# A change to a kernel

A Trainium2 kernel in Tile. Each change is traced through the code before it is run; then its result is given, and at the end why.

## The inputs

The reference program's inputs, by name, type and shape:

~~~text
x: float32 [8, 256, 256]
ctx_2048: float32 [8, 77, 512]
mask_BxS2_ik0: int32 [8, 77]
g_xattn: float32 [2]
g_ffn: float32 [2]
L0_xattn_b: float32 [1]
L0_ffn_gate_w: float32 [64, 256]
L0_ffn_gate_bias: float32 [64]
L0_ffn_Wg: float32 [64, 176, 256]
L0_ffn_Wu: float32 [64, 176, 256]
L0_ffn_Wd: float32 [64, 256, 176]
L0_ffn_Sg: float32 [352, 256]
L0_ffn_Su: float32 [352, 256]
L0_ffn_Sd: float32 [256, 352]
L1_xattn_w_qkv: float32 [768, 256]
L1_xattn_w_proj: float32 [256, 256]
L1_xattn_b_proj: float32 [256]
L1_ffn_norm_w: float32 [256]
L1_ffn_w1: float32 [1024, 256]
L1_ffn_w3: float32 [1024, 256]
L1_ffn_w2: float32 [256, 1024]
L1_ffn_gate_w: float32 [8, 256]
L1_ffn_a1: float32 [8, 16, 256]
L1_ffn_b1: float32 [8, 1024, 16]
L1_ffn_a3: float32 [8, 16, 256]
L1_ffn_b3: float32 [8, 1024, 16]
L1_ffn_a2: float32 [8, 16, 1024]
L1_ffn_b2: float32 [8, 256, 16]
~~~

## The kernel

This version passes the check below. Parts that the changes do not touch are left out, as marked.

~~~python
import numpy as np
from contextlib import ExitStack
import concourse.bass as bass
import concourse.tile as tile
from concourse import mybir
from concourse.masks import make_identity
from concourse._compat import with_exitstack
F32 = mybir.dt.float32
F32R = mybir.dt.float32r
BF = mybir.dt.bfloat16
F16 = mybir.dt.float16
I32 = mybir.dt.int32
# ... lines 13 to 15 left out
PSUM = bass.MemoryType.PSUM
P = 128
B, S, D = 8, 256, 256
T = B * S
NT = T // P
KC = 77
KP = 78
E, EI, TOPK = 64, 176, 8
# ... lines 24 to 34 stand in the diff
    return ap.to_broadcast(shape)
class K:
    pass
def consts(k):
# ... lines 39 to 48 left out
    k.iota = cp.tile([P, NSP + U], F16, name="iota")
    nc.gpsimd.iota(k.iota, pattern=[[1, NSP + U]], base=0, channel_multiplier=0,
                   allow_small_or_imprecise_dtypes=True)
    k.tokid = cp.tile([P, NT], F32, name="tokid")
    nc.gpsimd.iota(k.tokid, pattern=[[P, NT]], base=0, channel_multiplier=1,
# ... lines 54 to 59 left out
    nc.sync.dma_start(g[:, 0:2], k.gx.partition_broadcast(P))
    nc.sync.dma_start(g[:, 2:4], k.gf.partition_broadcast(P))
    k.tg = cp.tile([P, 4], F32, name="tg")
    nc.scalar.activation(k.tg, g, AF.Tanh)
    k.bb = cp.tile([P, 1], F32, name="bb")
    nc.sync.dma_start(k.bb, k.b0.partition_broadcast(P))
def lnstats(k, xt, pool, n=2):
    nc = k.nc
    st = pool.tile([P, n, 6], F32, name="lnst")
# ... lines 69 to 74 left out
    nc.vector.tensor_scalar(ve, mv[:, :, 1], 1e-5, None, ALU.add)
# ... lines 76 to 78 left out
def phase1(k, tc):
    nc = k.nc
    with ExitStack() as ctx:
        wp = ctx.enter_context(tc.tile_pool(name="p1w", bufs=1))
# ... lines 83 to 88 stand in the diff
        psT = ctx.enter_context(tc.tile_pool(name="psT", bufs=1, space=PSUM))
        mski = wp.tile([1, B, KC], I32, name="mski")
        mskb = wp.tile([1, B, 4, KC], BF, name="mskb")
# ... lines 92 to 99 left out
        def xload(a, b):
            nc.sync.dma_start(k.x1[:, 2 * a:2 * b, :], k.x[a * S:b * S, :].rearrange("(n p) d -> p n d", p=P))
# ... lines 102 to 104 left out
        nc.scalar.dma_start(vst, k.v)
        xload(1, 3)
        consts(k)
# ... lines 108 to 114 stand in the diff
                js = slice(32 * j, 32 * j + 32)
                nc.scalar.copy(kbd[b][js, :, j, :], kst[js, b])
            nc.gpsimd.memset(vaug[b][:, :, 32:33], 1.0)
            nc.gpsimd.tensor_copy(vaug[b][:, :, 0:32], vst[:, b].rearrange("q (h d) -> q h d", h=8))
        for j in range(2):
            nc.vector.tensor_scalar(mskb[:, :, j, :], mski, 1.0, 1e30, ALU.subtract, ALU.mult)
# ... lines 121 to 127 left out
        st = {}
        def rows(b, nm, scale):
            xt = k.x1[:, 2 * b:2 * b + 2, :]
            mv, rs = lnstats(k, xt, sp)
            if scale:
                nc.vector.tensor_scalar(rs, rs, scale, None, ALU.mult)
            h = bp.tile([P, 2, D], F32, name=nm)
            if not scale and b < HB:
                for j in range(2):
                    nc.gpsimd.tensor_scalar(h[:, j, :], xt[:, j, :], mv[:, j, 0:1], rs[:, j:j + 1], ALU.subtract, ALU.mult)
                return h
            nb = sp.tile([P, 2], F32, name="nb")
            nc.vector.scalar_tensor_tensor(nb, mv[:, :, 0], -1.0, rs, ALU.mult, ALU.mult)
            for j in range(2):
                nc.scalar.activation(h[:, j, :], xt[:, j, :], AF.Identity, bias=nb[:, j:j + 1], scale=rs[:, j:j + 1])
            return h
        def turn(h, dst):
            tp = psT.tile([P, 2, S], F32, name="tp")
            for c in range(2):
                for j in range(2):
                    nc.tensor.transpose(tp[:, c, j * P:(j + 1) * P], h[:, j, c * P:(c + 1) * P], k.identf)
            nc.scalar.copy(dst, tp)
# ... lines 150 to 156 left out
        def scores(u):
            b, j = u // 2, u % 2
            qT = st['qT', b]
            sps = psS.tile([P, 2, 512], F32, name="sps")
            for c in range(2):
                nc.tensor.matmul(sps[:, c, 0:308], k.onesb[0:1, :],
                                 mskb[0:1, b, :, :].rearrange("p a b -> p (a b)"), start=True, stop=False)
                nc.tensor.matmul(sps[:, c, 0:308], qT[:, c, j * P:(j + 1) * P],
                                 kbd[b][:, c].rearrange("p a q -> p (a q)"), start=False, stop=True)
            sv = sps[:, :, 0:308].rearrange("p c (h q) -> p c h q", h=4)
            nm = sp.tile([P, 2, 4], F32, name="nm")
            nc.vector.tensor_reduce(nm, sv, AX.X, ALU.max, negate=True)
            nc.vector.tensor_scalar(nm, nm, k.bb, k.bb, ALU.subtract, ALU.add)
# ... lines 170 to 173 left out
        def turn_p(u):
            ee = st.pop(('ee', u))
            st['p', u] = []
            for g in range(2):
                pt = psP.tile([KC, 4, P], F32, name=f"pt{g}")
                for hh in range(4):
                    nc.tensor.transpose(pt[:, hh, :], ee[:, 4 * g + hh, :], k.identf)
                pts = bp.tile([KC, 4, P], F32, name=f"pts{g}")
                (nc.vector.tensor_copy if g and u < PU else nc.scalar.copy)(pts, pt)
# ... lines 183 to 199 left out
        def r2(b):
            lg = psT.tile([P, 2, E], F32, name="tp")
# ... lines 202 to 206 left out
            nc.scalar.activation(sl, lg, AF.Exp, scale=-1.0)
            nc.vector.tensor_scalar(sl, sl, 1.0, None, ALU.add)
            nc.vector.reciprocal(sl, sl)
        def s0(q):
            scr = scq[:, q % 2]
            sf = bp.tile([P, 4, E], F32, name="sf", bufs=1)
            nc.vector.tensor_tensor(sf, scr, gbias.unsqueeze(1).to_broadcast([P, 4, E]), ALU.add)
# ... lines 214 to 230 left out
            nc.vector.tensor_tensor(gsx[:, :, 0:8], M1.rearrange("p (t g) o -> p t (g o)", t=4),
                                    m1.rearrange("p (t g) o -> p t (g o)", t=4), ALU.add)
            st['sf'] = sf
        def s1(q):
# ... lines 235 to 243 left out
            nc.vector.tensor_tensor(mk.rearrange("p t (g a) -> p (t g) a", a=8),
                                    sf.rearrange("p t (g a) -> p (t g) a", a=8),
                                    gm.rearrange("p t g -> p (t g)").unsqueeze(2).to_broadcast([P, 32, 8]), ALU.mult)
            nc.vector.tensor_scalar(mk, mk, 0.0, None, ALU.add)
            st['mk'] = mk
        def s2(q):
# ... lines 250 to 258 left out
            rk = psT.tile([P, 4, E], F32, name="tp")
            for j in range(4):
# ... lines 261 to 263 left out
                nc.vector.tensor_tensor(cum[:, t + 1, :], cum[:, t, :], selb[:, t, :], ALU.add)
            nc.scalar.copy(k.rank[:, 4 * q:4 * q + 4, :], rk)
        def s3(q):
            ws = bp.tile([P, 4, E], F32, name="ws", bufs=1)
            nc.vector.tensor_tensor(ws, k.sel[:, 4 * q:4 * q + 4, :], scq[:, q % 2], ALU.mult)
            den = sp.tile([P, 4], F32, name="den")
            nc.vector.tensor_reduce(den, ws, AX.X, ALU.add)
            nc.vector.tensor_scalar(den, den, 1e-20, None, ALU.add)
            nc.vector.reciprocal(den, den)
            nc.vector.tensor_scalar(den, den, 2.5, k.tg[:, 2:3], ALU.mult, ALU.mult)
            w = bp.tile([P, 4, E], F32, name="w", bufs=1)
            nc.vector.tensor_tensor(w, ws, den.unsqueeze(2).to_broadcast([P, 4, E]), ALU.mult)
            nc.sync.dma_start(k.hd[q * 512:(q + 1) * 512, D:].rearrange("(n p) e -> p n e", p=P), w)
# ... lines 277 to 283 stand in the diff
            if n % 2 == 0 and b + 1 < B:
                q0(b + 1)
                operands(b + 1)
            if 1 <= n <= NT:
                turn_p(n - 1)
            if 2 <= n <= NT + 1:
# ... lines 290 to 292 left out
            for lag, f in ((4, r0), (5, r1), (6, r2)):
                if n >= lag and (n - lag) % 2 == 0 and (n - lag) // 2 < B:
                    f((n - lag) // 2)
# ... lines 296 to 334 stand in the diff
        sp = ctx.enter_context(tc.tile_pool(name="ds", bufs=1))
        op = ctx.enter_context(tc.tile_pool(name="do", bufs=3))
        tp = ctx.enter_context(tc.tile_pool(name="dt", bufs=1))
# ... lines 338 to 343 stand in the diff
        nbi = sp.tile([P, E], I32, name="nbi")
        nc.vector.tensor_scalar(nbi, cnt, 127.0, None, ALU.add)
# ... lines 346 to 350 left out
        nc.vector.tensor_tensor_scan(inc, k.ones64, nbf, 0.0, ALU.mult, ALU.add)
        bs = sp.tile([P, E], F32, name="bs")
        nc.vector.tensor_tensor(bs, inc, nbf, ALU.subtract)
        nc.vector.tensor_scalar(bs, bs, 128.0, 1.0 + U * P, ALU.mult, ALU.add)
        hf = sp.tile([P, NT, 8, 2], F16, name="hf")
        lf = sp.tile([P, NT, 8, 2], F16, name="lf")
        ip = ps.tile([P, NSP], F32, name="ip")
        io = k.iota.rearrange("p (c d) -> p c d", d=2)
        for q in range(4):
            qs = slice(4 * q, 4 * q + 4)
            pe = k.pe[:, qs]
            nc.vector.tensor_tensor(pe, k.rank[:, qs], bs.unsqueeze(1).to_broadcast([P, 4, E]), ALU.add)
            nc.vector.tensor_tensor(pe, pe, k.sel[:, qs], ALU.mult)
            for t in range(4 * q, 4 * q + 4):
                nc.vector.max(k.v8[:, t, :], k.pe[:, t, :])
            nc.vector.tensor_scalar(k.posi[:, qs], k.v8[:, qs], -1.0, None, ALU.add)
            hi = op.tile([P, 4, 8], I32, name="hi")
            lo = op.tile([P, 4, 8], I32, name="lo")
            nc.vector.tensor_single_scalar(hi, k.posi[:, qs], 7, ALU.arith_shift_right)
            nc.vector.tensor_single_scalar(lo, k.posi[:, qs], 127, ALU.bitwise_and)
            nc.vector.tensor_copy(hf[:, qs], hi.unsqueeze(3).to_broadcast([P, 4, 8, 2]))
            nc.vector.tensor_copy(lf[:, qs], lo.unsqueeze(3).to_broadcast([P, 4, 8, 2]))
            for t in range(4 * q, 4 * q + 4):
                a = op.tile([P, 8, NSP], F16, name="oa")
                nc.vector.tensor_tensor(a.rearrange("p j (c d) -> p j c d", d=2),
                                        io[:, U // 2:].unsqueeze(1).to_broadcast([P, 8, NSP // 2, 2]),
                                        hf[:, t].unsqueeze(2).to_broadcast([P, 8, NSP // 2, 2]), ALU.is_equal)
                o = op.tile([P, 8, P], F16, name="ob")
                nc.vector.tensor_tensor(o.rearrange("p j (c d) -> p j c d", d=2),
                                        io[:, 0:P // 2].unsqueeze(1).to_broadcast([P, 8, P // 2, 2]),
# ... lines 381 to 391 stand in the diff
        nc.vector.tensor_single_scalar(k.nit, tot[:, 1:2], 2, ALU.arith_shift_right)
        nc.vector.tensor_single_scalar(tot[:, 1:2], k.nit, 2, ALU.arith_shift_left)
        nc.vector.tensor_tensor(tot[:, 1:2], tot[:, 1:2], tot[:, 0:1], ALU.subtract)
        nc.vector.tensor_copy(k.nb, nbi[0:1, :])
        nc.vector.tensor_tensor(k.nb[:, E - 1:E], nbi[0:1, E - 1:E], tot[:, 1:2], ALU.add)
# ... lines 397 to 401 left out
def expert_parts(x, j):
# ... lines 403 to 405 left out
    return slice(0, P if j < 2 else EH), slice(a, a + n), slice(o + a, o + a + n)
def experts(k, tc):
    nc = k.nc
    with ExitStack() as ctx:
# ... lines 410 to 419 stand in the diff
        sg = s.tile([P, EI], F32, name="sg")
        hm = s.tile([P, EI], F32, name="hm")
# ... lines 422 to 424 left out
        tp = p.tile([P, 2, P], F32, name="tp")
        gu = [p.tile([P, 2 * EI], F32, name=f"gu{i}") for i in range(3)]
        hp = p.tile([EH, 2, P], F32, name="hp")
        yp = p.tile([P, D], F32, name="yp")
        z = s.tile([P, D], F32, name="z")
        nc.gpsimd.memset(z, 0.0)
# ... lines 431 to 437 stand in the diff
        sx = [tc.alloc_semaphore(f"e_x{i}") for i in range(U)]
        sy = [tc.alloc_semaphore(f"e_y{i}") for i in range(2)]
# ... lines 440 to 443 left out
        def counter(e, c):
            v = e.alloc_register("slot")
            e.reg_mov(v, c)
            return v, lambda: e.reg_add(v, v, 1)
        def nest(e, first, rest, end=None, second=None, only=None):
            n = {}
            def load(x):
                r = [e.alloc_register(f"n{x + i}") for i in range(8)]
                e.reg_load(r, k.nb[0:1, x:x + 8])
                for i in range(8):
                    n[x + i] = e.snap(r[i], donate=True, min_val=1, max_val=T // P + U - 1)
# ... lines 455 to 477 left out
        with tc.tile_critical(), nc.Block() as block:
            @block.sync
            def _(e):
                for x in range(RL, E):
                    if x >= RL + 2:
                        e.wait_ge(S["wv"], x - RL - 1)
                    for (o, i), q in zip(expert_load(k, x), (sgu, swd)):
                        e.dma_start(o, i).then_inc(q[x % RL], 16)
                n = e.value_load(k.nit[0:1, 0:1], min_val=1, max_val=NIT)
                with e.If(n < NIT):
                    c = e.alloc_register("zeroed")
                    e.reg_mov(c, 0)
                    with e.Fori(n, NIT, 1) as t:
                        e.reg_add(c, c, 16)
                        e.dma_start(k.yd[bass.ds(t * U * P + U * P, U * P), :].rearrange("(n p) d -> p n d", p=P),
                                    z.unsqueeze(1).to_broadcast([P, U, D])).then_inc(S["sz"], 16)
                    e.wait_ge(S["sz"], c)
                    e.sem_inc(S["js"], 1)
            @block.gpsimd
            def _(e):
# ... lines 498 to 504 stand in the diff
                    e.sem_inc(S["gx"], 1)
                def store(row, h, c):
# ... lines 507 to 513 stand in the diff
                e.tensor_copy(ix, k.idx[:, 0:U]).then_inc(S["ix"], 1)
                e.wait_ge(S["ix"], 1)
                for u in range(U):
# ... lines 517 to 519 left out
                with e.Fori(0, n, 1) as t:
                    c = e.snap(t * 16 + 16)
                    for u in range(U):
                        if u < U - 1:
                            ready(u + 1, c)
                        e.tensor_copy(ix[:, u:u + 1], k.idx[:, bass.ds(t * U + U + u, 1)]).then_inc(S["ix"], 1)
                        e.wait_ge(S["ix"], t * U + u + 2)
                        if u == 1:
                            stored(1, c)
                            store(t * U * P, 0, t * U + 5)
                        if u == 3:
                            stored(0, c)
                            store(t * U * P + 2 * P, 1, t * U + 7)
                        e.wait_ge(S["vc"], t * U + u + 3)
                        e.sem_inc(S["jp"], 1)
                        gather(u)
                    ready(0, c + 16)
                for u in range(1, U):
                    ready(u, n * 16 + 16)
                stored(1, n * 16 + 16)
                store(n * U * P, 0, n * U + 5)
                store(n * U * P + 2 * P, 1, n * U + 7)
# ... lines 542 to 544 left out
            def _(e):
                begin(e, "p")
                v, step = counter(e, 4)
                def rows():
                    for c in range(2):
                        i = e.transpose(tp[:, c, :], xs[:, c * P:(c + 1) * P], k.identf)
                    i.then_inc(S["pt"], 1)
                def hidden():
                    e.wait_ge(S["vm"], v)
                    for c in range(2):
                        i = e.transpose(hp[:, c, :], hm[:, c * EH:(c + 1) * EH], k.identf)
                    i.then_inc(S["ph"], 1)
                def down(x):
                    h = [wh[x % RH][0:EH, 4 * EI + c * D:4 * EI + (c + 1) * D] for c in range(2)]
                    l = [wl[x % RH][0:EH, 4 * EI + c * D:4 * EI + (c + 1) * D] for c in range(2)]
                    e.wait_ge(S["ah"], v)
                    for c in range(2):
                        e.matmul(yp, hh[:, c, :], h[c], start=(c == 0), stop=False)
                        e.matmul(yp, hh[:, c, :], l[c], start=False, stop=False)
                    e.wait_ge(S["vh"], v)
                    for c in range(2):
                        i = e.matmul(yp, hl[:, c, :], h[c], start=False, stop=(c == 1))
                    i.then_inc(S["pd"], 1)
                def slot(x, q):
                    h = [wh[x % RH][:, c * 2 * EI:(c + 1) * 2 * EI] for c in range(2)]
                    l = [wl[x % RH][:, c * 2 * EI:(c + 1) * 2 * EI] for c in range(2)]
                    e.wait_ge(S["ax"], v)
# ... lines 572 to 586 stand in the diff
                nest(e, slot, slot, down)
                hidden()
                e.wait_ge(S["ay"], v)
                step()
                down(E - 1)
            @block.scalar
            def _(e):
# ... lines 594 to 600 stand in the diff
                        return
                    if x >= RL and j % 2 == 0:
                        e.wait_ge((sgu if j == 0 else swd)[x % RL], 16 * (x // RL))
                    r, a, b = expert_parts(x, j)
                    e.activation(wh[x % RH][r, a], raw[r, b], AF.Copy).then_inc(S["wa"], 1)
                def split_rows(c):
                    e.wait_ge(S["pt"], c)
                    e.activation(xh, tp, AF.Copy).then_inc(S["ax"], 1)
# ... lines 609 to 614 stand in the diff
                    e.activation(ys[:, at], yp, AF.Copy).then_inc(S["ay"], 1)
# ... lines 616 to 660 stand in the diff
                    e.wait_ge(S["wa"], 4 * (x - 2) + j + 1)
                    r, a, b = expert_parts(x, j)
                    i = e.tensor_tensor(wl[x % RH][r, a], raw[r, b], wh[x % RH].bitcast(F32)[r, a], ALU.subtract)
                    if j == 3:
                        i.then_inc(S["wv"], 1)
                def split_rows(c):
                    e.wait_ge(S["ax"], c)
                    e.tensor_tensor(xl, tp, xh.bitcast(F32), ALU.subtract).then_inc(S["vx"], 1)
                def split_hidden():
                    e.wait_ge(S["ah"], v)
                    e.tensor_tensor(hl, hp, hh.bitcast(F32), ALU.subtract).then_inc(S["vh"], 1)
# ... lines 672 to 695 stand in the diff
def split(k, hi, lo, src, sc=1.0, eng='act'):
    nc = k.nc
    if eng == 'act':
        nc.scalar.activation(hi, src, AF.Copy, scale=sc)
    else:
        nc.vector.tensor_scalar(hi, src, sc, None, ALU.mult)
    if sc == 1.0:
        nc.vector.tensor_tensor(lo, src, hi.bitcast(F32), ALU.subtract)
    else:
        nc.vector.scalar_tensor_tensor(lo, src, sc, hi.bitcast(F32), ALU.mult, ALU.subtract)
# ... lines 706 to 710 left out
def attn1(k, tc):
    nc = k.nc
    with ExitStack() as ctx:
        zp = ctx.enter_context(tc.tile_pool(name="az", bufs=2))
        sp = ctx.enter_context(tc.tile_pool(name="as", bufs=4))
        rp = {i: ctx.enter_context(tc.tile_pool(name=f"a{i}", bufs=1)) for i in (1, 0, 2)}
        bp = ctx.enter_context(tc.tile_pool(name="ab", bufs=2))
        dp = ctx.enter_context(tc.tile_pool(name="ad", bufs=2, space=bass.MemoryType.DRAM))
        psM = ctx.enter_context(tc.tile_pool(name="aM", bufs=2, space=PSUM))
# ... lines 720 to 725 stand in the diff
        wqh = bp.tile([P, 2, 768], F32R, name="wqh", bufs=1)
        wql = bp.tile([P, 2, 768], F32R, name="wql", bufs=1)
        wph = zp.tile([P, 2, D], F32R, name="wph", bufs=1)
        wpl = zp.tile([P, 2, D], F32R, name="wpl", bufs=1)
# ... lines 730 to 739 left out
        gw1 = zp.tile([P, 2, 8], F32, name="gw1", bufs=1)
        nc.sync.dma_start(gw1, k.gate1T.rearrange("(c p) e -> p c e", p=P))
        nw = zp.tile([P, 2], F32, name="nw", bufs=1)
        nc.sync.dma_start(nw, k.normw.rearrange("(c p) -> p c", p=P))
        io8 = zp.tile([P, 8], F32, name="io8", bufs=1)
# ... lines 745 to 750 stand in the diff
        for i in range(NB3):
            a = rp[i].tile([P, 8, KP + S], F32R, name=f"kT{i}")
            kTs.append(a)
# ... lines 754 to 757 left out
            a = rp[i].tile([P, 16, 32], F32, name=f"vc{i}")
            vcs.append(a)
        def ring(i, copy):
            for o in (32, 96):
                copy(kTs[i][o:o + 32].rearrange("p a b -> p (a b)"), k.onesb[o:o + 32, 0:1].to_broadcast([32, 8 * (KP + S)]))
# ... lines 763 to 766 left out
        turns = [0, 1, 2, 0, 1, 3] * 4
        for t in range(2, NT, 2):
            turns += [t, t + 1, t + 2, t + 3][:NT - t] * 4
        seen = [0] * NT
        def gather(i):
# ... lines 772 to 780 stand in the diff
                nc.sync.dma_start(dr[u], t.bitcast(F32).rearrange("p c q -> p (c q)"))
            for j, u in enumerate(order):
                for par in range(2):
# ... lines 784 to 786 left out
        def split_(hi, lo, src, sc=1.0):
            nc.scalar.activation(hi, src, AF.Copy, scale=sc)
            yield
            if sc == 1.0:
                nc.vector.tensor_tensor(lo, src, hi.bitcast(F32), ALU.subtract)
            else:
                nc.vector.scalar_tensor_tensor(lo, src, sc, hi.bitcast(F32), ALU.mult, ALU.subtract)
        def rows(h, xt, mv, rs):
            nb = sp.tile([P, 2], F32, name="nb")
            nc.vector.scalar_tensor_tensor(nb, mv[:, :, 0], -1.0, rs, ALU.mult, ALU.mult)
            for j in range(2):
                nc.scalar.activation(h[:, j, :], xt[:, j, :], AF.Identity, bias=nb[:, j:j + 1], scale=rs[:, j:j + 1])
        def prep(b):
            i = b % NB3
            xt = k.x1[:, 2 * b:2 * b + 2, :]
# ... lines 802 to 807 left out
            def pd():
                st[b, 'k'] = bp.tile([P, 2, KP], F32, name="kraw", bufs=1)
                nc.sync.dma_start(st[b, 'k'], k.kTp[b])
                yield
            def p0():
# ... lines 813 to 815 left out
                yield
                h = st[b, 'h'] = zp.tile([P, 2, D], F32, name="h")
                rows(h, xt, mv, rs)
                for j in range(2):
                    nc.gpsimd.tensor_tensor(xt[:, j, :], xt[:, j, :], bpr, ALU.add)
            def p1():
                h = st.pop((b, 'h'))
                tp = psM.tile([P, 2, S], F32, name="m")
                for c in range(2):
                    for j in range(2):
                        nc.tensor.transpose(tp[:, c, j * P:(j + 1) * P], h[:, j, c * P:(c + 1) * P], k.identf)
                yield from split_(hh, hl, tp)
            def qk(w):
                m = psM.tile([P, 2, S], F32, name="m")
                for u in range(2):
                    o = slice(w * 256 + u * P, w * 256 + (u + 1) * P)
# ... lines 832 to 835 left out
            def p2():
# ... lines 837 to 839 left out
                yield from split_(qh, ql, m, 0.25)
                spread(qTs[i], qh, ql, 2 * S, "q", (0, 0, 1))
            def p3():
                m = qk(1)
                yield from split_(kh[:, :, KP:], kl[:, :, KP:], m)
                spread(kTs[i], kh, kl, 2 * (KP + S), "k", (0, 1, 0))
            def p4():
                nc.sync.dma_start(vcs[i][0:KC, :, 0:16], k.v[:, b].rearrange("q (h d) -> q h d", h=16))
                m = psM.tile([P, 2, 256], F32, name="m")
                for j in range(2):
                    for c in range(2):
                        js = slice(j * P, (j + 1) * P)
# ... lines 852 to 883 left out
        def scores(b, n):
# ... lines 885 to 889 left out
                sc = psT.tile([P, 2, S], F32, name="ss")[0:KC]
# ... lines 891 to 894 left out
            ss = psT.tile([P, 2, S], F32, name="ss")
# ... lines 896 to 919 left out
        def fin(b):
# ... lines 921 to 962 left out
            def f1():
                h = st.pop((b, 'f'))
                tp = psM.tile([P, 2, S], F32, name="m")
                for c in range(2):
                    for j in range(2):
                        nc.tensor.transpose(tp[:, c, j * P:(j + 1) * P], h[:, j, c * P:(c + 1) * P], k.identf)
                for c in range(2):
                    nc.scalar.activation(ts[:, c, :], tp[:, c, :], AF.Copy, scale=nw[:, c:c + 1])
                yield
            def f2():
# ... lines 973 to 977 left out
                yield
# ... lines 979 to 983 left out
                nc.vector.tensor_tensor(e, lg, mxx.unsqueeze(2).to_broadcast([P, 2, 8]), ALU.add)
                nc.scalar.activation(e, e, AF.Exp)
            def f3():
                yield
                e, t = st['fe'], 2 * b - 2
                sm = sp.tile([P, 4], F32, name="fsm", bufs=2)
                nc.vector.tensor_reduce(sm, e, AX.X, ALU.add)
                nc.vector.reciprocal(sm, sm)
                pr = sp.tile([P, 4, 8], F32, name="fpr", bufs=2)
                nc.vector.tensor_tensor(pr, e, sm.unsqueeze(2).to_broadcast([P, 4, 8]), ALU.mult)
# ... lines 994 to 1001 left out
                nc.vector.tensor_tensor(dn, v[:, :, 0], v[:, :, 1], ALU.add)
                nc.vector.reciprocal(dn, dn)
                wn = st['wn'] = sp.tile([P, 4, 2], F32, name="fwn", bufs=2)
                nc.vector.tensor_tensor(wn, v[:, :, 0:2], dn.unsqueeze(2).to_broadcast([P, 4, 2]), ALU.mult)
# ... lines 1006 to 1008 left out
                ex = st['ex'] = zp.tile([P, 4, 2, 8 * 16], BF, name="fex", bufs=1)
                nc.gpsimd.tensor_copy(ex.rearrange("p a b (c d) -> p (a b c) d", d=16),
                                      oh.rearrange("p a b -> p (a b)").unsqueeze(2).to_broadcast([P, 64, 16]))
            def f4():
                ex = st['ex']
                for i in range(2):
# ... lines 1015 to 1019 left out
                    nc.scalar.copy(k.mk[:, 0:2, o:o + S], mp)
                wp_ = psM.tile([8, P], F32, name="m")
                nc.tensor.transpose(wp_, st['wn'].rearrange("p t k -> p (t k)"), k.identf)
                yield
                wt = sp.tile([8, P], F32, name="fwt", bufs=2)
                nc.scalar.copy(wt, wp_)
                nc.sync.dma_start(k.wd[2 * b - 2:2 * b + 2].rearrange("t k q -> (t k) q"), wt)
            (a0, a1, a2), (c0, c1, c2) = L
            return dict(b00=a0, b01=c0, b10=a1, b11=c1, b20=a2, b21=c2, f0=f0, f1=f1, f2=f2, f3=f3, f4=f4)
        def run(*pieces):
            for p in pieces:
                list(p() or ())
        head = [(h, j) for h in range(20) for j in range(2)]
        A = {0: prep(0), 1: prep(1)}
        ring(0, nc.scalar.copy)
        ring(1, nc.scalar.copy)
        ring(2, nc.vector.tensor_copy)
# ... lines 1037 to 1043 stand in the diff
            mf0(0)
            run(A[1]['p2'], A[1]['p3'], A[1]['p4'])
            mf1(0)
            for h, j in head[32:]:
                smax(h // 16, h % 16, j)
        for t in pcs:
            nc.gpsimd.memset(t[64:128], 0.0)
        PS = {-14: 'pd', -6: 'p0', -2: 'p1', -1: 'p2', 3: 'p3', 7: 'p4'}
# ... lines 1052 to 1054 left out
        with tc.manual_schedule(engines={mybir.EngineType.PE}):
            for n in range(-14, NG + 25):
                new = []
                if n + LEAD < len(turns):
                    gather(n + LEAD)
                for lag, p in PS.items():
                    c = (n - lag) // 16 + 2
                    if (n - lag) % 16 == 0 and c < B:
                        if p == 'pd':
                            A[c] = prep(c)
                        new.append(A[c][p])
# ... lines 1066 to 1072 left out
                live = [g for g in new if next(g, live) is not live] + live
# ... lines 1074 to 1091 left out
                live = [g for g in live if next(g, live) is not live]
            while live:
                live = [g for g in live if next(g, live) is not live]
def ffn1(k, tc):
    nc = k.nc
    FC = 8
    NG = T // 512
    with ExitStack() as ctx:
        p0, p1, p2, p3, p4 = [ctx.enter_context(tc.tile_pool(name=f"f{i}", bufs=1)) for i in range(5)]
        pso = ctx.enter_context(tc.tile_pool(name="fo", bufs=1, space=PSUM))
        psh = [ctx.enter_context(tc.tile_pool(name=f"fh{i}", bufs=2, space=PSUM)) for i in range(2)]
        psq = ctx.enter_context(tc.tile_pool(name="fqp", bufs=1, space=PSUM))
        wh, wl = [[p.tile([P, 1152], F32R, name=f"{n}{f}") for f, p in enumerate((p3, p4, p1, p1, p1, p0, p0, p0))]
                  for n in ("wh", "wl")]
        uh = p4.tile([P, 768], F32R, name="uh")
        ul = p4.tile([P, 768], F32R, name="ul")
        G = {}
        def rows(g):
            sl = slice(g * 512, (g + 1) * 512)
            if g % 2:
                t = [k.fwp.tile([P, 1152], F32R, name="fst")[:, 0:1024].rearrange("p (c q) -> p c q", c=2) for i in range(2)]
            else:
                t = [p4.tile([P, 2, 512], F32R, name=n) for n in ("th", "tl")]
# ... lines 1115 to 1169 left out
        def down(g, f):
# ... lines 1171 to 1175 left out
            at = p1.tile([P, 512], F32, name="at", bufs=1)
# ... lines 1177 to 1232 left out
    t = k.fwp.tile([P, 1152], F32, name="fst")
# ... lines 1234 to 1242 left out
    u = k.fwp.tile([P, 768], F32, name="fst0", bufs=1)
# ... lines 1244 to 1248 left out
def body(ctx, tc, aps, out, dbg=None, upto=9):
# ... lines 1250 to 1255 left out
    k.dpool = ctx.enter_context(tc.tile_pool(name="dpool", bufs=1, space=bass.MemoryType.DRAM))
    pp = ctx.enter_context(tc.tile_pool(name="persist", bufs=1))
    k.hT = k.ts = pp.tile([P, 2, T], F32, name="hT")
    k.x1 = pp.tile([P, NT, D], F32, name="x1")
    k.posi = pp.tile([P, NT, 8], I32, name="posi")
    k.hd = k.dpool.tile([T, DW], F32, name="hd")
    k.wd = k.dpool.tile([NT, 2, P], F32, name="wd")
    k.yd = k.dpool.tile([(NIT + 1) * U * P, D], F32, name="yd")
    with ExitStack() as c2:
# ... lines 1265 to 1276 left out
        k.shp = c2.enter_context(tc.tile_pool(name="shw", bufs=1))
# ... lines 1278 to 1291 left out
    k.fwp = ctx.enter_context(tc.tile_pool(name="fweights", bufs=2))
# ... lines 1293 to 1300 left out
    ctx = f('ctx_2048')
# ... lines 1302 to 1341 left out
~~~

## The check

Each version is built for the chip and then run in the instruction-level simulator with its race detector on. The run must end, and the outputs must be finite and agree with the reference within bounds. A version can fail by a data race, a semaphore race, a deadlock, NaN or inf, wrong values, a read of memory that it has not written, or a refusal by the build. The simulator fills memory that was never written with NaN and refuses most reads of bytes that still belong to an earlier tile. Tile gives a tile its slot at its first write; tiles of one tag take their slots in the order in which the code first writes them, while other ready work may be reordered; a deadlock over slots is found when the kernel is built.

## Change 1, to the kernel above

~~~diff
--- before.py
+++ after.py
@@ -24,11 +24,13 @@
 EH = EI // 2
 SI = 352
 DW = D + E
+DS = 2 * D
 U = 4
 NIT = ((T * TOPK + E * (P - 1)) // P + U - 1) // U
 NSP = (NIT + 1) * U
 EW = 4 * EI + 2 * D
 RH, RL = 4, 6
+SP1, SP2 = 2, 2
 SC0 = 32 ** -0.5
 HB, PU = 0, 11
 def bc(ap, shape):
@@ -83,6 +85,7 @@
         sp = ctx.enter_context(tc.tile_pool(name="p1s", bufs=4))
         bp = ctx.enter_context(tc.tile_pool(name="p1b", bufs=2))
         ep = ctx.enter_context(tc.tile_pool(name="p1e", bufs=1))
+        xp = ctx.enter_context(tc.tile_pool(name="p1x", bufs=1))
         psS = ctx.enter_context(tc.tile_pool(name="psS", bufs=2, space=PSUM))
         psP = ctx.enter_context(tc.tile_pool(name="psP", bufs=1, space=PSUM))
         psO = ctx.enter_context(tc.tile_pool(name="psO", bufs=1, space=PSUM))
@@ -108,7 +111,8 @@
         nc.sync.dma_start(gw, k.gateT.rearrange("(c p) e -> p c e", p=P))
         nc.sync.dma_start(gbias, k.gb.partition_broadcast(P))
         xload(3, 8)
-        shared_load(k)
+        a, b = [k.shp.tile([P, 2 * SI], F32, name=f"sgu{c}") for c in range(2)]
+        shared_load(k, a, b, k.shp.tile([P, 3 * D], F32, name="sd"))
         def operands(b):
             nc.gpsimd.memset(kbd[b], 0.0)
             for j in range(4):
@@ -277,7 +281,14 @@
         q0(0)
         operands(0)
         q1(0)
-        for n in range(NT + 13):
+        def shtiles(n):
+            if n == "g":
+                t = psS.tile([P, 2, 512], F32, name="sps")
+                return t[:, 0], t[:, 1]
+            if n == "yp":
+                return psP.tile([P, D], F32, name="pt0")
+            return xp.tile([P, 4, D] if n == "y" else [P, 512], F32, name=f"x{n}")
+        def step(n):
             u, b = n, n // 2
             if u < NT:
                 scores(u)
@@ -296,39 +307,61 @@
             for lag, f in ((9, s0), (10, s1), (11, s2), (12, s3)):
                 if n >= lag and (n - lag) % 4 == 0 and (n - lag) // 4 < 4:
                     f((n - lag) // 4)
+        for n in range(NT + 1):
+            step(n)
+        sh = shared(k, shtiles, 0, False)
+        with tc.manual_schedule(engines={mybir.EngineType.PE}):
+            for n in range(NT + 1, NT + 13):
+                spend(sh, SP1)
+                step(n)
+            spend(sh, 99)
 SCH = [(0, 118), (118, 118), (236, 116)]
-def shared_load(k):
+def shared_load(k, a, b, d):
     nc = k.nc
-    k.sgu = [k.shp.tile([P, 2, SI], F32, name=f"sgu{c}") for c in range(2)]
-    k.sd = k.shp.tile([P, 3, D], F32, name="sd")
+    k.sgu, k.sd = [t[:, 0:2 * SI].rearrange("p (w i) -> p w i", w=2) for t in (a, b)], d
     for c in range(2):
         nc.sync.dma_start(k.sgu[c][:, 0, :], k.sgT[c * P:(c + 1) * P, :])
         nc.sync.dma_start(k.sgu[c][:, 1, :], k.suT[c * P:(c + 1) * P, :])
     for m, (o, n) in enumerate(SCH):
-        nc.sync.dma_start(k.sd[0:n, m, :], k.sdT[o:o + n, :])
-def shared(k, tp, psh, psy, g):
+        nc.sync.dma_start(k.sd[0:n, m * D:(m + 1) * D], k.sdT[o:o + n, :])
+def shared(k, tiles, g, dve):
     nc = k.nc
     at = []
     for m, (o, n) in enumerate(SCH):
-        gu = [psh.tile([P, 512], F32, name=f"g{w}") for w in range(2)]
+        gu = tiles("g")
         for w in range(2):
             for c in range(2):
                 nc.tensor.matmul(gu[w][0:n, :], k.sgu[c][:, w, o:o + n], k.hT[:, c, g * 512:(g + 1) * 512],
                                  start=(c == 0), stop=(c == 1))
-        sg = tp.tile([P, 512], F32, name="sg", bufs=2)
+                yield
+        sg = tiles("sg")
         nc.scalar.activation(sg[0:n], gu[0][0:n], AF.Silu)
-        up = tp.tile([P, 512], F32, name="up", bufs=2)
-        nc.scalar.activation(up[0:n], gu[1][0:n], AF.Copy, scale=k.tg[0:n, 2:3])
-        a = tp.tile([P, 512], F32, name=f"at{m}", bufs=2)
-        nc.gpsimd.tensor_tensor(a[0:n], sg[0:n], up[0:n], ALU.mult)
+        a = tiles(m)
+        if dve:
+            nc.vector.tensor_tensor(a[0:n], sg[0:n], gu[1][0:n], ALU.mult)
+        else:
+            up = tiles("up")
+            nc.scalar.activation(up[0:n], gu[1][0:n], AF.Copy, scale=k.tg[0:n, 2:3])
+            nc.gpsimd.tensor_tensor(a[0:n], sg[0:n], up[0:n], ALU.mult)
         at.append(a)
-    y = tp.tile([P, 4, D], F32, name="y", bufs=2)
+    y = None if dve else tiles("y")
     for j in range(4):
-        yp = psy.tile([P, D], F32, name="yp")
+        yp = tiles("yp")
         for m, (o, n) in enumerate(SCH):
-            nc.tensor.matmul(yp, at[m][0:n, j * P:(j + 1) * P], k.sd[0:n, m, :], start=(m == 0), stop=(m == 2))
-        nc.scalar.copy(y[:, j], yp)
-    nc.gpsimd.dma_start(out=k.x1[:, 4 * g:4 * g + 4, :], in_=y, accum_op=ALU.add)
+            nc.tensor.matmul(yp, at[m][0:n, j * P:(j + 1) * P], k.sd[0:n, m * D:(m + 1) * D], start=(m == 0), stop=(m == 2))
+            if m == 1:
+                yield
+        xr = k.x1[:, 4 * g + j, :]
+        if dve:
+            nc.vector.scalar_tensor_tensor(xr, yp, k.tg[:, 2:3], xr, ALU.mult, ALU.add)
+        else:
+            nc.scalar.copy(y[:, j], yp)
+        yield
+    if not dve:
+        nc.gpsimd.dma_start(out=k.x1[:, 4 * g:4 * g + 4, :], in_=y, accum_op=ALU.add)
+def spend(g, n):
+    for _ in range(n):
+        next(g, None)
 def dispatch(k, tc):
     nc = k.nc
     with ExitStack() as ctx:
@@ -338,6 +371,14 @@
         psh = ctx.enter_context(tc.tile_pool(name="dpg", bufs=2, space=PSUM))
         psy = ctx.enter_context(tc.tile_pool(name="dpy", bufs=2, space=PSUM))
         ps = ctx.enter_context(tc.tile_pool(name="dps", bufs=1, space=PSUM))
+        def shtiles(n):
+            if n == "g":
+                return [psh.tile([P, 512], F32, name=f"g{w}") for w in range(2)]
+            if n == "yp":
+                return psy.tile([P, D], F32, name="yp")
+            return tp.tile([P, 4, D] if n == "y" else [P, 512], F32, name=f"x{n}")
+        sh = shared(k, shtiles, 1, False)
+        ctx.enter_context(tc.manual_schedule(engines={mybir.EngineType.PE}))
         cend = k.cum[:, NT, :]
         cnt = ps.tile([P, E], F32, name="cnt")
         nc.tensor.matmul(cnt, k.onesb, cend, start=True, stop=True)
@@ -381,11 +422,11 @@
                                         lf[:, t].unsqueeze(2).to_broadcast([P, 8, P // 2, 2]), ALU.is_equal)
                 ot = op.tile([P, 8, P], F16, name="ot")
                 nc.scalar.activation(ot, o, AF.Copy, scale=k.tokid[:, t:t + 1])
+                spend(sh, SP2)
                 for j in range(8):
                     nc.tensor.matmul(ip, ot[:, j], a[:, j], start=(t == 0 and j == 0), stop=(t == NT - 1 and j == 7))
+        spend(sh, 99)
         nc.vector.tensor_copy(k.idx, ip)
-        for g in range(T // 512):
-            shared(k, tp, psh, psy, g)
         tot = sp.tile([1, 2], I32, name="tot")
         nc.vector.tensor_copy(tot[:, 0:1], inc[0:1, E - 1:E])
         nc.vector.tensor_scalar(tot[:, 1:2], inc[0:1, E - 1:E], U - 1.0, None, ALU.add)
@@ -410,10 +451,9 @@
         s = ctx.enter_context(tc.tile_pool(name="ex", bufs=1))
         p = ctx.enter_context(tc.tile_pool(name="exp", bufs=1, space=PSUM))
         wh, wl, raw = k.wh, k.wl, k.raw
-        xg = s.tile([P, U * DW], F32, name="xg")
-        ys = s.tile([P, U * D], F32, name="ys")
+        xg = s.tile([P, U * DS], F32, name="xg")
+        ys = s.tile([P, U * DS], F32, name="ys")
         ix = s.tile([P, U], I32, name="ix")
-        wr = s.tile([P, U * E], F32, name="wr")
         xs = s.tile([P, D], F32, name="xs")
         xh = s.tile([P, 2, P], F32R, name="xh")
         xl = s.tile([P, 2, P], F32R, name="xl")
@@ -431,7 +471,7 @@
         nc.vector.memset(hm, 0.0)
         nc.vector.memset(yp, 0.0)
         nc.gpsimd.memset(ys, 0.0)
-        start = dict(pt=2, pg=3, ph=3, pd=4, as_=4, ax=3, ac=2, ah=4, ay=5, vm=4, vx=3, vh=4, vc=2, gx=1, gy=3)
+        start = dict(pt=3, pg=3, ph=3, pd=4, as_=4, ax=3, ac=2, ah=4, ay=5, vm=4, vx=3, vh=4, vc=2, gx=2, gy=3)
         S = {n: tc.alloc_semaphore("e_" + n) for n in list(start) + ["wa", "wv", "ix", "sz", "jp", "js"]}
         sgu = [tc.alloc_semaphore(f"e_gu{i}") for i in range(RL)]
         swd = [tc.alloc_semaphore(f"e_wd{i}") for i in range(RL)]
@@ -498,7 +538,7 @@
                 begin(e, "g")
                 n = e.value_load(k.nit[0:1, 0:1], min_val=1, max_val=NIT)
                 def gather(u):
-                    e.indirect_dma_start(out=xg[:, u * DW:(u + 1) * DW], out_offset=None, in_=k.hd,
+                    e.indirect_dma_start(out=xg[:, u * DS:u * DS + DW], out_offset=None, in_=k.hd,
                                          in_offset=bass.IndirectOffsetOnAxis(ap=ix[:, u:u + 1], axis=0)).then_inc(sx[u], 16)
                 def ready(u, c):
                     e.wait_ge(sx[u], c)
@@ -507,7 +547,7 @@
                     e.wait_ge(S["ay"], c)
                     e.sem_inc(S["jp"], 1)
                     e.dma_start(k.yd[bass.ds(row, 2 * P), :].rearrange("(n p) d -> p n d", p=P),
-                                ys[:, h * 2 * D:(h + 1) * 2 * D].rearrange("p (n d) -> p n d", n=2)).then_inc(sy[h], 16)
+                                ys[:, h * 2 * DS:(h + 1) * 2 * DS].rearrange("p (n d) -> p n d", n=2)[:, :, 0:D]).then_inc(sy[h], 16)
                 def stored(h, c):
                     e.wait_ge(sy[h], c)
                     e.sem_inc(S["gy"], 2)
@@ -572,15 +612,15 @@
                     for c in range(2):
                         e.matmul(gu[q], xh[:, c, :], h[c], start=(c == 0), stop=False)
                     hidden()
-                    e.wait_ge(S["vx"], v)
                     for c in range(2):
                         e.matmul(gu[q], xh[:, c, :], l[c], start=False, stop=False)
+                    e.wait_ge(S["vx"], v)
                     for c in range(2):
                         i = e.matmul(gu[q], xl[:, c, :], h[c], start=False, stop=(c == 1))
                     i.then_inc(S["pg"], 1)
-                    e.wait_ge(S["ay"], v)
                     e.wait_ge(S["ac"], v)
                     rows()
+                    e.wait_ge(S["ay"], v)
                     step()
                 e.wait_ge(S["ac"], 3)
                 rows()
@@ -594,7 +634,7 @@
                 begin(e, "a")
                 v, step = counter(e, 4)
                 ro = e.alloc_register("ring")
-                e.reg_mov(ro, 2)
+                e.reg_mov(ro, 2 * DS)
                 e.activation(dum, k.identf[:, 0:1], AF.Silu)
                 def part(x, j):
                     if x >= E:
@@ -609,6 +649,8 @@
                 def take_rows(c, at):
                     e.wait_ge(S["gx"], c)
                     e.activation(xs, xg[:, at], AF.Copy).then_inc(S["ac"], 1)
+                def place():
+                    return bass.ds(e.snap(ro, min_val=0, max_val=(U - 1) * DS), D)
                 def put_y(at):
                     e.wait_ge(S["pd"], v)
                     e.wait_ge(S["gy"], v)
@@ -616,45 +658,47 @@
                 def split_hidden():
                     e.wait_ge(S["ph"], v)
                     e.activation(hh, hp, AF.Copy).then_inc(S["ah"], 1)
-                def place(w=D):
-                    return bass.ds(e.snap(ro, min_val=0, max_val=U - 1) * w, D)
                 def bump():
-                    step()
-                    e.reg_add(ro, ro, 1)
-                    e.reg_alu(ro, ro, U - 1, ALU.bitwise_and)
+                    e.reg_add(ro, ro, DS)
+                    e.reg_alu(ro, ro, U * DS - 1, ALU.bitwise_and)
                 def slot(x, q, p0=None, p1=None):
-                    put_y(place())
+                    at = place()
+                    put_y(at)
                     split_hidden()
                     if p0:
                         part(*p0)
                     e.wait_ge(S["pg"], v)
                     e.activation(sg, gu[q][:, 0:EI], AF.Silu).then_inc(S["as_"], 1)
+                    step()
                     split_rows(v)
-                    take_rows(v, place(DW))
+                    take_rows(v, at)
                     bump()
                     if p1:
                         part(*p1)
                 def only(x):
                     part(x + 2, 2)
                     part(x + 2, 3)
-                take_rows(2, slice(0, D))
-                split_rows(3)
-                take_rows(3, slice(DW, DW + D))
+                take_rows(3, slice(0, D))
+                split_rows(4)
+                take_rows(4, slice(DS, DS + D))
                 nest(e, lambda x, q: slot(x, q, (x + 2, 0), (x + 2, 1)), slot,
                      second=lambda x, q: slot(x, q, (x + 2, 2), (x + 2, 3)), only=only)
                 put_y(place())
                 split_hidden()
+                step()
                 bump()
                 put_y(place())
             @block.vector
             def _(e):
                 begin(e, "v")
                 v, step = counter(e, 5)
-                ro, r2 = e.alloc_register("ring"), e.alloc_register("next")
+                ro = e.alloc_register("ring")
                 e.reg_mov(ro, 0)
-                def take_weights(c, u):
-                    e.wait_ge(S["ac"], c)
-                    e.tensor_copy(wr[:, bass.ds(u * E, E)], xg[:, bass.ds(u * DW + D, E)]).then_inc(S["vc"], 1)
+                def place():
+                    return e.snap(ro, min_val=0, max_val=(U - 1) * DS)
+                def take_weights():
+                    at = place()
+                    e.tensor_copy(ys[:, D:][:, bass.ds(at, E)], xg[:, D:][:, bass.ds(at, E)]).then_inc(S["vc"], 1)
                 def part(x, j):
                     if x < 2 or x >= E:
                         return
@@ -672,24 +716,22 @@
                 def slot(x, q, p0=None, p1=None):
                     split_hidden()
                     e.wait_ge(S["as_"], v)
-                    w = wr[:, bass.ds(e.snap(ro, min_val=0, max_val=U - 1) * E + x, 1)]
+                    w = ys[:, D + x:][:, bass.ds(place(), 1)]
                     e.scalar_tensor_tensor(hm, sg, w, gu[q][:, EI:2 * EI], ALU.mult, ALU.mult).then_inc(S["vm"], 1)
+                    e.reg_add(ro, ro, DS)
+                    e.reg_alu(ro, ro, U * DS - 1, ALU.bitwise_and)
                     split_rows(v)
+                    step()
+                    take_weights()
                     if p0:
                         part(*p0)
-                    e.reg_alu(r2, ro, 2, ALU.bitwise_xor)
-                    take_weights(v, e.snap(r2, min_val=0, max_val=U - 1))
                     if p1:
                         part(*p1)
-                    step()
-                    e.reg_add(ro, ro, 1)
-                    e.reg_alu(ro, ro, U - 1, ALU.bitwise_and)
                 def only(x):
                     part(x + 2, 1)
                     part(x + 2, 2)
-                take_weights(3, 0)
                 split_rows(4)
-                take_weights(4, 1)
+                take_weights()
                 nest(e, lambda x, q: slot(x, q, (x + 1, 3), (x + 2, 0)), slot,
                      second=lambda x, q: slot(x, q, (x + 2, 1), (x + 2, 2)), only=only)
                 split_hidden()
@@ -720,6 +762,7 @@
         psS = ctx.enter_context(tc.tile_pool(name="aS", bufs=3, space=PSUM))
         psT = ctx.enter_context(tc.tile_pool(name="aT", bufs=2, space=PSUM))
         psV = ctx.enter_context(tc.tile_pool(name="aV", bufs=1, space=PSUM))
+        shared_load(k, *[k.fwp.tile([P, 1152], F32, name="fst") for c in range(2)], k.fwp.tile([P, 768], F32, name="fst0", bufs=1))
         bpr = zp.tile([P, D], F32, name="bpr", bufs=1)
         nc.sync.dma_start(bpr, k.bproj.partition_broadcast(P))
         nc.vector.tensor_scalar(bpr, bpr, k.tg[:, 1:2], None, ALU.mult)
@@ -745,6 +788,12 @@
         nc.vector.tensor_copy(io8, k.iota[:, 0:8])
         st = {}
         pcs = [rp[1].tile([P, 2, S], F32, name=f"pc{i}") for i in range(3)]
+        def shtiles(n):
+            if n == "g":
+                return [psS.tile([P, 512], F32, name="s") for w in range(2)]
+            if n == "yp":
+                return psT.tile([P, D], F32, name="ss")
+            return zp.tile([P, 512], F32, name="h") if n == "sg" else pcs[n].rearrange("p a b -> p (a b)")
         NB3 = 3
         LEAD = 70
         kTs, qTs, vas, vcs = [], [], [], []
@@ -772,9 +821,13 @@
             t = turns[i]
             j = seen[t]
             seen[t] += 1
-            nc.gpsimd.indirect_dma_start(out=k.x1[:, t, :], out_offset=None, in_=k.yd,
-                                         in_offset=bass.IndirectOffsetOnAxis(ap=k.posi[:, t, j:j + 1], axis=0),
-                                         compute_op=ALU.add)
+            ins = nc.gpsimd.indirect_dma_start(out=k.x1[:, t, :], out_offset=None, in_=k.yd,
+                                               in_offset=bass.IndirectOffsetOnAxis(ap=k.posi[:, t, j:j + 1], axis=0),
+                                               compute_op=ALU.add).ins
+            if i:
+                tc.add_manual_dep(ins, st['g'], mybir.DependencyInfo(mybir.DependencyClass.NoSync, mybir.DependencyReason.DATA),
+                                  reason="turns")
+            st['g'] = ins.name
         def spread(dst, hi, lo, n, nm, order):
             dr = dp.tile([2, P, n], F32, name="sp" + nm)
             for u, t in enumerate((hi, lo)):
@@ -1037,7 +1090,10 @@
         for i in range(LEAD - 14):
             gather(i)
         with tc.manual_schedule(engines={mybir.EngineType.PE}):
-            run(A[0]['pd'], A[0]['p0'], A[1]['pd'], A[0]['p1'], A[0]['p2'], A[0]['p3'], A[0]['p4'])
+            run(A[0]['pd'])
+            for g in (2, 3):
+                run(lambda: shared(k, shtiles, g, True))
+            run(A[0]['p0'], A[1]['pd'], A[0]['p1'], A[0]['p2'], A[0]['p3'], A[0]['p4'])
             run(A[1]['p0'], A[1]['p1'])
             for h, j in head[:32]:
                 smax(h // 16, h % 16, j)
~~~

### Trace

1. Hunks in order.
- Constants: `DS = 512`, `SP1 = SP2 = 2`.
- phase1: new pool `p1x`; shared weights go into passed tiles; the loop body becomes `step(n)`; `shared` group 0 is interleaved from n = 17 using `sps` and `pt0`.
- `shared`: becomes a generator with a `dve` form.
- dispatch: group 1 is interleaved, with PE under `manual_schedule`.
- experts: `xg` and `ys` get stride DS; `wr` is gone and its weights sit in `ys`; `pt` starts at 3 and `gx` at 2; the `vx` and `ay` waits and `step()` move; `take_weights` loses its `ac` wait.
- attn1: weights are reloaded into `fst`/`fst0`; groups 2 and 3 run using `s`, `ss`, `h` and `pcs`; gathers are chained by `add_manual_dep`.

2. phase1. There are 2·3 + 2·4 = 14 yields, and 12 steps spend 24, so the generator finishes. The last `scores` is n = 15 and the last `turn_p` is n = 16, so from n = 17 `sps` and `pt0` serve only `shared`. Each tile is consumed before the next of its tag needs the slot. PSUM is 4 + 2 + 1 + 1 banks as before. Group 0 reads tokens 0 to 511 of `hT`, batches 0 and 1, whose r stages run at n = 4 to 8. The 14 KiB of `p1x` cannot be totalled against the left-out tiles.

3. Shapes in `shared`. `t[:, 0:704]` split in two gives `[P, 2, 352]`; `sd` at 768 columns holds three blocks of 256. Each `a[0:n]` is written and read on the same n rows. In the `dve` form, `sg * gu[1]` and `yp * tg + xr` each take one PSUM tensor, which is legal on VectorE. Scaling by `tg` moves past the linear down product, so the value is unchanged.

4. dispatch. 16 trips spend 32, enough for 14 yields. The `ip` accumulation is interleaved with matmuls into other tiles' banks, so no `first_mm` clears its bits. The bank total is 4 + 2 + 2 = 8. Shared buffers shrink from two each to one, so space falls.

5. experts, scalar and PE counts. With `pt` at 3, the prologue's `rows()` makes 4 and `split_rows(4)` meets it. In slot i, PE's `rows()` makes 5+i; scalar has stepped to 5+i before `split_rows(v)`. `gx` starts at 2, `ready(0)` makes 3 for `take_rows(3)`, and slot i asks for 5+i, row i+2. `ac` goes 3, 4, 5+i; PE in slot i waits for 4+i. All agree.

6. Does moving PE's waits expose a buffer? The `l` matmuls need `xh`, covered by `ax`, and `wl`. For `wl`, `hidden()` still stands before them, and its wait on `vm` covers the parts that vector issued before that increment; the rest of `nest` is left out. `tp` is rewritten by `rows()` still after `wait_ge(S["vx"], v)`. `yp` is rewritten in `down` after `wait_ge(S["ah"], v)`, and scalar's `split_hidden` follows `put_y`, so the later `ay` wait exposes nothing.

7. Ring offsets. Scalar `ro` is 1024, 1536, 0, 512 under the mask 2047. `put_y(at)` in slot i writes y of row i−2, and `take_rows(v, at)` reads row i+2, the same ring index. At the end the two `put_y` calls land at 1024 and 1536. The widest reads end at 1536 + 256 + 64 = 1856 of 2048.

8. Removed `ac` wait. The prologue's vector `split_rows(4)` waits `ax >= 4`; scalar's increment comes after `take_rows(3)`, which waited `gx >= 3`. In slot i, `ax >= 5+i` follows `take_rows` of row i+1. So the gather has landed before `take_weights` copies row i+1.

9. Reuse of `xg`. Weights of row r make `vc` 3+r, and GpSimd waits `t * U + u + 3` before refilling row 4t+u. That weight copy follows `ax = r+4`, which follows `pt = r+4`, which follows `ac = r+3`, so the row copy is finished too.

10. Does copying one slot later close a wait cycle? At t=0, u=1: `ready(2)` and `stored(1)` (`gy` = 5) come before the wait `vc >= 4`, which slot 0 meets with `gy >= 4`. At u=3: `stored(0)` makes `gy` 7, the store needs `ay >= 7` from slot 1, then `vc >= 6` comes from slot 2, whose `gy >= 6` is met. Scalar's later `take_rows` in slot 2 wants `gx >= 7`, but vector needs only the earlier `split_rows`. At t=1, u=0: `vc >= 7` is slot 3, after `ready(0, c + 16)` gave `gx` 7. The last wait, 4n+2, is below the final 4n+3. No cycle.

11. Weights inside `ys`. The store reads `[:, :, 0:D]`, `put_y` writes D columns, and the weights sit at D to D+E: disjoint bytes. `ys` is zeroed before the block.

12. Is the copy visible when `hm` reads its scalar? Formerly the copy preceded an increment that led back to the reading slot. Now `take_weights` of slot i−1 is followed by slot i's `split_hidden`, then `scalar_tensor_tensor` with `w`. The `as_` wait leads back to `vx` of slot i−1, issued before the copy, so along this chain no semaphore covers this read. The Trainium skill (VectorE: DVE Perf Modes) states that such a scalar is stale for consecutive operations, and that one intervening DVE operation removes it. `split_hidden` always intervenes, itself held by `ah`. The value is right by that rule; whether the detector also wants a semaphore is not settled here.

13. attn1. The first 56 gathers touch tiles 0 to 7; groups 2 and 3 add to tiles 8 to 15. `hT` is the same tile as `ts`, but `f1` writes it later and the dependency is tracked. `pcs` rows 64 to 128 are zeroed after these uses. `h` is 512 floats either way, and two `gu` fit the three buffers of `aS`. The gather chain points each gather to its predecessor, which waits on nothing later. Whether an earlier call holds `fst0` lies in left-out lines.

14. Forecast. No certain fault appears: counts, ring indices and slot orders all close. The riskiest access is the weight read of step 12, closed for its value by `split_hidden` standing between copy and read; a race report there is the main remaining risk, ahead of a held `fst` slot or space. A pass is the likelier result.

Verdict before the run: it passes the check (chance of passing: 60 in 100).

### Result

The version failed with a data race.

~~~text
RaceCondition: Single-core race (core 0)
READ(ys_2184) without proper synchronization with prior op WRITE(ys_2184) which is DVE instruction #482, but this READ is only synchronized with DVE instructions through #481.
Prior Instruction I-16112 : DVE TensorCopy out=[dt.float32@ys_2184_set:R[DVE_tmp_33563][[2048, 128], [1, 64]]] in=[dt.float32@xg_2183_set:R[DVE_tmp_33565][[2048, 128], [1, 64]]]  update:S[e_vc]++1
Current Instruction I-16122 : DVE TensorScalarPtr out=[dt.float32@hm_2190_set:[[176, 128], [1, 176]]] in=[dt.float32@sg_2189_set:[[176, 128], [1, 176]], dt.float32@ys_2184_set:R[DVE_tmp_33571][[2048, 128], [1, 1]], dt.float32@gu2_2197_set+176:[[352, 128], [1, 176]]] op0=AluOpType.mult reverse0=False op1=AluOpType.mult reverse1=False apply_transpose=False is_tensor_scalar_addr=False is_scalar_tensor_tensor=True is_tensor_tensor_scan=False negate_second_output=False  update:S[e_vm]++1
~~~

## Trying a fix

Step 12 found this read and left the detector's view open. Instruction #482 on DVE is the TensorCopy of `take_weights` into `ys_2184`; the TensorScalarPtr writing `hm` reads it, synchronized only through #481. A wait on `e_vc` for row i's own copy, count 3+i, must precede that read.

~~~diff
--- before.py
+++ after.py
@@ -695,4 +695,6 @@
                 ro = e.alloc_register("ring")
                 e.reg_mov(ro, 0)
+                wc = e.alloc_register("copied")
+                e.reg_mov(wc, 3)
                 def place():
                     return e.snap(ro, min_val=0, max_val=(U - 1) * DS)
@@ -717,4 +719,6 @@
                     split_hidden()
                     e.wait_ge(S["as_"], v)
+                    e.wait_ge(S["vc"], wc)
+                    e.reg_add(wc, wc, 1)
                     w = ys[:, D + x:][:, bass.ds(place(), 1)]
                     e.scalar_tensor_tensor(hm, sg, w, gu[q][:, EI:2 * EI], ALU.mult, ALU.mult).then_inc(S["vm"], 1)
~~~

The prologue copy brings `vc` to 3 and slot 0 waits for 3; each slot then makes one copy and the next slot waits for one more. The producer stands earlier on the same engine, so no cycle arises. One register is added where the change had freed `r2`. The remaining risks are a second race hidden behind this one, in the moved waits or in `attn1`, and wrong values; a pass is likelier. Chance of passing: 77 in 100.

The patched version passed the check.

The run confirms that with the wait on `vc` placed before the multiply the detector objects to nothing else; the patched version was not run on a chip. It cures the fault: the increment waited for sits on the very copy that wrote `w`. GpSimd's counts stay untouched. Given up is any overlap of that copy's completion with the multiply, and `wc` takes one register.

## Why change 1 failed

The rule comes from the message: a read must be ordered with the earlier write by a semaphore chain or an explicit drain, even on one engine.

Before the change the copy ran two slots ahead, so the slot between put a later `vx` increment into the chain that `as_` waits on. Of the prologue's copies, row 0 stood before `split_rows(4)`, and row 1 had slot 0 between.

On a chip, likely only the checker objects: the Trainium skill on VectorE perf modes measures that one intervening DVE operation removes the stale scalar, and `split_hidden` intervenes. This exact pair is not run there.

The trace in hindsight. Step 12 established that "no semaphore covers this read", then closed it with "The value is right by that rule" and left the detector unsettled. A measured timing effect on the chip is no order for a race detector, and the check stated that the detector was on. The same skill page says that AWS's compiler treats a same-engine read-after-write as needing a semaphore.

Step 14's "No certain fault appears" was false: it ranked this read as a remaining risk and forecast a pass, although no printed wait supplies the missing edge (the rest of `nest` is left out). The counts of `vc` in steps 9 and 10 recount correctly and hold in the patched version too, where its start stays at 2: the prologue copy makes 3, slot 3 makes 7, and the last GpSimd wait is 4n+2.

Step 2 also miscounted the yields, and step 4 repeated the number. The first `yield` of `shared` stands inside the `for c in range(2)` loop, so there are 4·3 + 2·4 = 20, not 14. This did not decide the run: 24 calls in phase1 and 32 in dispatch still finish the generator, which needs 21.

To carry over. When a change moves a write closer to a read of the same bytes on the same engine, find an increment on the write itself, or on a later compute instruction of that engine, that the read waits for, directly or through a chain of waits, or put an explicit drain between the two. An intervening instruction may save the value on the chip, but it does not satisfy the race detector.
